# A change to a kernel

A Trainium2 kernel in raw Bass for eight cores. Each change is traced through the code before it is run; then its result is given, and at the end why.

## The inputs

From the reference program:

~~~python
kernel_name = 'mk_sandwich_d1_jaxref_1024_4b3356'
def setup_inputs(seed: int = 0):
    np.random.seed(seed)
    _w = jnp.asarray
    def _L0_attn_setup():
        import jax, jax.numpy as jnp
        import numpy as np
        B, S, D = (4, 2048, 1024)
        key = jax.random.key(seed)
        ks = jax.random.split(key, 7)
        s = 1.0 / np.sqrt(D)
        return {'x': jax.random.normal(ks[0], (B, S, D), dtype=jnp.float32), 'Wq': jax.random.normal(ks[1], (D, D), dtype=jnp.float32) * s, 'bq': jnp.zeros((D,), dtype=jnp.float32), 'Wk': jax.random.normal(ks[2], (D, D), dtype=jnp.float32) * s, 'bk': jnp.zeros((D,), dtype=jnp.float32), 'Wv': jax.random.normal(ks[3], (D, D), dtype=jnp.float32) * s, 'bv': jnp.zeros((D,), dtype=jnp.float32)}
    _L0_attn_in = _L0_attn_setup()
    def _L0_ffn_setup():
        import jax, jax.numpy as jnp
        import numpy as np
        from jax import lax
        DIM = 1024
        N_EXPERTS = 16
        TOPK = 4
        N_GROUPS = 4
        TOPK_GROUPS = 2
        ROUTE_SCALE = 1.0
        INTER = 512
        SHARED_INTER = 2 * INTER
        def _gate(x, gate_w):
            T = x.shape[0]
            logits = x @ gate_w.T
            scores = jax.nn.softmax(logits.astype(jnp.float32), axis=-1)
            original_scores = scores
            g = scores.reshape(T, N_GROUPS, N_EXPERTS // N_GROUPS)
            group_scores = g.max(axis=-1)
            _, gidx = lax.top_k(group_scores, TOPK_GROUPS)
            gmask = jnp.zeros_like(group_scores).at[jnp.arange(T)[:, None], gidx].set(1.0)
            masked = (g * gmask[..., None]).reshape(T, N_EXPERTS)
            _, indices = lax.top_k(masked, TOPK)
            weights = jnp.take_along_axis(original_scores, indices, axis=1)
            weights = weights * ROUTE_SCALE
            return (weights.astype(x.dtype), indices)
        key = jax.random.key(seed)
        ks = jax.random.split(key, 8)
        s = lambda fan_in: 1.0 / np.sqrt(fan_in)
        return {'x': jax.random.normal(ks[0], (2, 1024, DIM), dtype=jnp.float32), 'gate_w': jax.random.normal(ks[1], (N_EXPERTS, DIM), dtype=jnp.float32) * s(DIM), 'w1': jax.random.normal(ks[2], (N_EXPERTS, DIM, INTER), dtype=jnp.float32) * s(DIM), 'w2': jax.random.normal(ks[3], (N_EXPERTS, INTER, DIM), dtype=jnp.float32) * s(INTER), 'w3': jax.random.normal(ks[4], (N_EXPERTS, DIM, INTER), dtype=jnp.float32) * s(DIM), 'ws1': jax.random.normal(ks[5], (DIM, SHARED_INTER), dtype=jnp.float32) * s(DIM), 'ws2': jax.random.normal(ks[6], (SHARED_INTER, DIM), dtype=jnp.float32) * s(SHARED_INTER), 'ws3': jax.random.normal(ks[7], (DIM, SHARED_INTER), dtype=jnp.float32) * s(DIM)}
    _L0_ffn_in = _L0_ffn_setup()
    _d = {
        "L0_attn_x": _L0_attn_in["x"],
        "L0_attn_Wq": _L0_attn_in["Wq"],
        "L0_attn_bq": _L0_attn_in["bq"],
        "L0_attn_Wk": _L0_attn_in["Wk"],
        "L0_attn_bk": _L0_attn_in["bk"],
        "L0_attn_Wv": _L0_attn_in["Wv"],
        "L0_attn_bv": _L0_attn_in["bv"],
        "L0_ffn_gate_w": _L0_ffn_in["gate_w"],
        "L0_ffn_w1": _L0_ffn_in["w1"],
        "L0_ffn_w2": _L0_ffn_in["w2"],
        "L0_ffn_w3": _L0_ffn_in["w3"],
        "L0_ffn_ws1": _L0_ffn_in["ws1"],
        "L0_ffn_ws2": _L0_ffn_in["ws2"],
        "L0_ffn_ws3": _L0_ffn_in["ws3"],
    }
    _x0 = _d["L0_attn_x"]
    _d["L0_attn_x"] = jax.random.normal(jax.random.fold_in(jax.random.key(seed), 1), (16, 2048, 1024), dtype=_x0.dtype)
    del _x0
    return _d
~~~

## The kernel

This version passes the check below. Parts that the changes do not touch are left out, as marked.

~~~python
import numpy as np
import contextlib
import concourse.bass as bass
import concourse.mybir as mybir
from concourse.bass_utils import run_bass_kernel_spmd
F32 = mybir.dt.float32
BF16 = mybir.dt.bfloat16
I32 = mybir.dt.int32
U32 = mybir.dt.uint32
AF = mybir.ActivationFunctionType
ALU = mybir.AluOpType
AX = mybir.AxisListType
P = 128
D = 1024
DS = D // P
INTER = 512
NEXP = 16
TOPK = 4
EPS = 1e-5
NCORES = 8
NB = 2
S = 2048
TT = S // P
NT = NB * TT
NTOK = NB * S
CH = 512
NCH = S // CH
ISQ = 1.0 / 32.0
FAR = 4096
RT = (NTOK * TOPK - 256) // 256 + NEXP
NI = 2 * RT
NBLK = NTOK // 256
NA = 4
UNITS = [("A", k) for k in range(NA)] + [("R", i) for i in range(RT)] + [("B", k) for k in range(NA, NBLK)]
NU = len(UNITS)
FIRST_B = NA + RT
HALVES = [1 if kind == "R" else 2 for kind, _ in UNITS]
H0 = [sum(HALVES[:n]) for n in range(NU)]
PAIRS = []
# ... lines 40 to 44 left out
COMB = [2 * blk + q for _, blk, _ in PAIRS for q in range(2)]
def roots_at(p):
    turn, _, kind = PAIRS[p]
    return (turn, 2) if kind == "B" else (turn + 1, 1)
def norm_at(p):
    return roots_at(p + 1) if p + 1 < len(PAIRS) else (NU, 3)
class Chain:
    def __init__(self, eng, sem):
        self.eng = eng
        self.sem = sem
        self.n = 0
    def after(self, instruction):
        instruction.then_inc(self.sem, 1)
        self.n += 1
        self.eng.wait_ge(self.sem, self.n)
def y_bank(n, q, dh):
    c = 4 * n + 2 * q + dh
    return 5 + c % 2 if n < NA else 4 + c % 3
def y_before(n, q, dh):
    for c in range(4 * n + 2 * q + dh - 1, -1, -1):
        m, r = divmod(c, 4)
        if y_bank(m, r // 2, r % 2) == y_bank(n, q, dh):
            return m, r // 2, r % 2
    return None
def build():
    nc = bass.Bass("TRN2", target_bir_lowering=False, dynamic_dma_scratch_size=8192)
    x_in = nc.dram_tensor("x", [NTOK, D], F32, kind="ExternalInput").ap()
    Wq = nc.dram_tensor("Wq", [D, D], F32, kind="ExternalInput").ap()
    Wk = nc.dram_tensor("Wk", [D, D], F32, kind="ExternalInput").ap()
    Wv = nc.dram_tensor("Wv", [D, D], F32, kind="ExternalInput").ap()
    bqd = nc.dram_tensor("bq", [DS, P], F32, kind="ExternalInput").ap()
    bkd = nc.dram_tensor("bk", [DS, P], F32, kind="ExternalInput").ap()
    bvd = nc.dram_tensor("bv", [1, D], F32, kind="ExternalInput").ap()
    gate_w = nc.dram_tensor("gate_w", [NEXP, D], F32, kind="ExternalInput").ap()
    w1 = nc.dram_tensor("w1", [NEXP, D, INTER], F32, kind="ExternalInput").ap()
    w2 = nc.dram_tensor("w2", [NEXP, INTER, D], F32, kind="ExternalInput").ap()
    w3 = nc.dram_tensor("w3", [NEXP, D, INTER], F32, kind="ExternalInput").ap()
    ws1 = nc.dram_tensor("ws1", [D, 2 * INTER], F32, kind="ExternalInput").ap()
    ws2 = nc.dram_tensor("ws2", [2 * INTER, D], F32, kind="ExternalInput").ap()
    ws3 = nc.dram_tensor("ws3", [D, 2 * INTER], F32, kind="ExternalInput").ap()
    out_t = nc.dram_tensor("out", [NTOK, D], F32, kind="ExternalOutput").ap()
    x1d = nc.dram_tensor("x1d", [NTOK, D], F32, kind="Internal").ap()
    xn2d = nc.dram_tensor("xn2d", [NTOK, D], BF16, kind="Internal").ap()
    zd = nc.dram_tensor("zd", [NA * 256, D], F32, kind="Internal").ap()
    yd = nc.dram_tensor("yd", [RT * 256, D], F32, kind="Internal").ap()
    wb1 = nc.dram_tensor("wb1", [NEXP * P, 4096], BF16, kind="Internal").ap()
    wb3 = nc.dram_tensor("wb3", [NEXP * P, 4096], BF16, kind="Internal").ap()
    wb2 = nc.dram_tensor("wb2", [NEXP * P, 4096], BF16, kind="Internal").ap()
    with contextlib.ExitStack() as ctx:
        ent = ctx.enter_context
        def sb(name, cols, dt):
            return ent(nc.sbuf_tensor(name, [P, cols], dt))
        identb = sb("identb", P, BF16)
# ... lines 98 to 100 left out
        bq3 = sb("bq3", 24, BF16)
# ... lines 102 to 111 left out
        EK = sb("EK", NT * TOPK, F32)
        bvr = sb("bvr", D, F32)
        urep = sb("urep", D, BF16)
        XNB = sb("XNB", 2048, BF16)
        XS = sb("XS", 2048, F32)
        RA = sb("RA", 16384, F32)
        RV = sb("RV", 16384, BF16)
        RG = sb("RG", 8192, F32)
        RX = sb("RX", 16384, BF16)
        RM = sb("RM", 8192, BF16)
        RT_ = sb("RT", 8192, BF16)
        PS = ent(nc.psum_tensor("PS", [P, 4096], F32))
        def sem(name):
            return ent(nc.semaphore(name))
        def ring(name, n):
            return [sem(f"{name}{i}") for i in range(n)]
        d_small, d_wv, d_wq, d_wk = sem("d_small"), sem("d_wv"), sem("d_wq"), sem("d_wk")
# ... lines 129 to 133 left out
        t_setup, t_wvT, t_T, t_V, t_u, t_b, t_M, t_G = [sem("t_" + n) for n in ("setup", "wvT", "T", "V", "u", "b", "M", "G")]
        t_sc, t_av, t_gt, t_gm = [sem("t_" + n) for n in ("sc", "av", "gt", "gm")]
        t_x, t_h1, t_h3, t_y, t_p1, t_tot, t_oh = [sem("t_" + n) for n in ("x", "h1", "h3", "y", "p1", "tot", "oh")]
        v_own, v_bq, v_bG, v_st1, v_n1, v_r, v_V = [sem("v_" + n) for n in ("own", "bq", "bG", "st1", "n1", "r", "V")]
# ... lines 138 to 140 left out
        s_setup, s_wvT, s_sd1, s_xnT, s_u, s_M, s_G, s_exp = [sem("s_" + n) for n in ("setup", "wvT", "sd1", "xnT", "u", "M", "G", "exp")]
# ... lines 142 to 147 left out
        Wv_b, Wq_b, Wk_b = RAb[:, 0:8192], RAb[:, 8192:16384], RAb[:, 16384:24576]
        XS0 = RA[:, 12288:16384]
        Ab = RAb
        xnT, GT, V, M, WvT = RX, RGb, RV, RM, RT_
# ... lines 152 to 212 left out
        Y = [RA[:, 10240 + i * 1024:10240 + (i + 1) * 1024] for i in range(4)]
        Xg = [RT_[:, i * 2048:(i + 1) * 2048] for i in range(3)]
        XT = [XS[:].bitcast(BF16)[:, i * 2048:(i + 1) * 2048] for i in range(2)]
# ... lines 216 to 218 left out
        def bank(i, w=1):
            return PS[:, i * 512:(i + w) * 512]
        def bankb(i):
            return PS[:, i * 512:(i + 1) * 512].bitcast(BF16)
        def rows(t, i, n=P):
            return t[i * n:(i + 1) * n, :]
        def blocks(ap, a):
            return ap.rearrange("p (a t) -> p a t", a=a)
        def col(ap, i):
            return ap[:, i:i + 1]
        def mean(s):
            return lnm[:, 4 * s:4 * s + 1]
        def var(s):
            return lnm[:, 4 * s + 1:4 * s + 2]
        def rstd(s):
            return lnm[:, 4 * s + 2:4 * s + 3]
        def mrstd(s):
            return lnm[:, 4 * s + 3:4 * s + 4]
        def xnb(gti):
            if gti < TT:
                return xnb0[:, gti * D:(gti + 1) * D]
            return XNB[:, (gti % 2) * D:(gti % 2 + 1) * D]
        def xs(gti):
            if gti < TT:
                return XS0[:, (gti % 4) * D:(gti % 4 + 1) * D]
            return XS[:, (gti % 2) * D:(gti % 2 + 1) * D]
        def xs_landed(eng, gti):
            if gti < TT:
                eng.wait_ge(d_x0[gti % 4], 16 * (gti // 4 + 1))
            else:
                eng.wait_ge(d_x1[gti % 2], 16 * ((gti - TT) // 2 + 1))
        def y_evicted(eng, n, q, dh):
            kind, i = UNITS[n]
            if kind == "A":
                eng.wait_ge(s_y, 4 * n + 2 * q + dh + 1)
            elif kind == "R" and dh == 0:
                eng.wait_ge(s_y, 4 * NA + 2 * i + q + 1)
            elif kind == "R":
                eng.wait_ge(v_y, 2 * i + q + 1)
            else:
                eng.wait_ge(v_z, 4 * (n - FIRST_B) + 2 * q + dh + 1)
        def xg_landed(eng, n):
            routed = UNITS[n][0] == "R"
            turns = [m for m in range(n % 3, n + 1, 3) if (UNITS[m][0] == "R") == routed]
            eng.wait_ge((d_xg if routed else d_xs)[n % 3], 32 * len(turns))
        def all_stored(eng):
            for i in range(4):
                eng.wait_ge(d_y[i], 16 * len([m for m in range(2 * FIRST_B) if m % 4 == i]))
        @block.sync
        def _(q):
# ... lines 269 to 280 left out
            def load_residual(i):
                q.dma_start(out=xr[i % 4], in_=rows(x_in, i)).then_inc(d_xr[i % 4], 16)
            def store_xn2(i):
                q.wait_ge(g_xb, i + 1)
                q.dma_start(out=rows(xn2d, i), in_=xn2b[i % 2]).then_inc(d_xns[i % 2], 16)
            for b in range(NB):
# ... lines 287 to 289 left out
                for kb in range(TT):
# ... lines 291 to 302 left out
                    if b == 1 and kb == 3:
                        q.wait_ge(t_V, NT)
                        for k in range(2):
                            q.wait_ge(d_xns[k], 16 * (TT // 2))
# ... lines 307 to 311 left out
            def load_rows(n):
                q.wait_ge(t_x, 2 * (n - 3) + 2)
                for k in range(2):
                    q.wait_ge(d_xns[k], 16 * (NT // 2))
                for h in range(2):
                    q.dma_start(out=Xg[n % 3][:, h * D:(h + 1) * D],
                                in_=rows(xn2d, 2 * UNITS[n][1] + h)).then_inc(d_xs[n % 3], 16)
            def store_y(n):
                kind, i = UNITS[n]
                for h in range(2):
                    m = 2 * n + h
                    if kind == "A":
                        q.wait_ge(s_y, 4 * n + 2 * h + 2)
                        dst = rows(zd, 2 * i + h)
                    else:
                        q.wait_ge(s_y, 4 * NA + 2 * i + h + 1)
                        q.wait_ge(v_y, 2 * i + h + 1)
                        dst = rows(yd, 2 * i + h)
                    q.dma_start(out=dst, in_=Y[m % 4]).then_inc(d_y[m % 4], 16)
            for n in range(FIRST_B):
                if 3 <= n + 2 < NA or n + 2 >= FIRST_B:
# ... lines 333 to 336 left out
            def finish(pair):
                for h in range(2):
                    c = 2 * pair + h
                    q.wait_ge(g_o, c + 1)
                    q.dma_start(out=rows(out_t, COMB[c]), in_=x1l[c % 4]).then_inc(d_out[c % 4], 16)
# ... lines 342 to 353 left out
                        if c >= 4:
                            q.wait_ge(g_o, c - 3)
                        q.dma_start(out=acc[c % 4], in_=rows(zd, COMB[c])).then_inc(d_z[c % 4], 16)
                if pair >= 1:
                    finish(pair - 1)
            finish(len(PAIRS) - 1)
            for i in range(4):
                q.wait_ge(d_out[i], 16 * NT // 4)
        @block.gpsimd
        def _(g):
            own = Chain(g, g_own)
            last_w, last_x, last_y = g.to_reg(NEXP * P - 1), g.to_reg(NTOK - 1), g.to_reg(RT * 256 - 1)
            for h in range(2):
                g.dma_start(out=blocks(Wv_b, DS)[:, 4 * h:4 * h + 4, :],
                            in_=Wv[512 * h:512 * h + 512, :].rearrange("(a p) d -> p a d", p=P)).then_inc(d_wv, 16)
            g.memset(identb[:], 0.0)
            g.memset(identf[:], 0.0)
            g.memset(epsc[:], EPS)
            own.after(g.iota(smx[:, 0:16].bitcast(I32), pattern=[[1, 16]], base=0, channel_multiplier=0))
            own.after(g.tensor_copy(iota16[:], smx[:, 0:16].bitcast(I32)))
            own.after(g.iota(smx[:, 0:1].bitcast(I32), pattern=[[1, 1]], base=0, channel_multiplier=1))
            g.tensor_copy(pcol[:], smx[:, 0:1].bitcast(I32))
            g.affine_select(out=identb[:], in_=identb[:], compare_op=ALU.not_equal,
                            fill=1.0, base=0, pattern=[[-1, P]], channel_multiplier=1)
            g.affine_select(out=identf[:], in_=identf[:], compare_op=ALU.not_equal,
                            fill=1.0, base=0, pattern=[[-1, P]], channel_multiplier=1).then_inc(g_const, 1)
            for W, dst, landed in ((Wq, Wq_b, d_wq), (Wk, Wk_b, d_wk)):
                for h in range(2):
                    g.dma_start(out=blocks(dst, DS)[:, 4 * h:4 * h + 4, :],
                                in_=W[512 * h:512 * h + 512, :].rearrange("(a p) d -> p a d", p=P)).then_inc(landed, 16)
            def convert(k):
                e, piece = divmod(k, 3)
                if k >= 4:
                    g.wait_ge(d_cast[k % 4], 16 * (k // 4))
                src, dst, na = ((w1, wb1, 8), (w3, wb3, 8), (w2, wb2, 4))[piece]
                g.dma_start(out=rows(dst, e).rearrange("p (a i) -> p a i", a=na),
                            in_=src[e].rearrange("(a p) i -> p a i", p=P)).then_inc(d_cast[k % 4], 16)
            turns = iter(range(3 * NEXP))
            def convert_next(ready, value):
                g.wait_ge(ready, value)
                convert(next(turns))
            for j in (1, 6, 11):
                convert_next(t_M, j)
            for b in range(NB):
                if b == 1:
                    for j in (1, 4, 7, 10, 13):
                        convert_next(t_V, TT + j)
                for j in (1, 6, 11, 16, 21, 26):
                    convert_next(t_G, b * NCH * DS + j)
                for j in (1, 2, 4, 5, 7, 8, 10, 11, 13, 14, 15):
                    convert_next(t_sc, b * TT + j)
                if b == 1:
                    g.wait_ge(v_n1, NT)
                    g.memset(Lt, 1.0)
                    g.memset(onesb, 1.0)
# ... lines 409 to 413 left out
                    g.wait_ge(t_G, 2 * NCH * DS)
                    for W, dst, na in ((ws1, SW1, 8), (ws3, SW3, 8), (ws2, SW2, 8)):
                        for h in range(2):
                            g.dma_start(out=blocks(dst[:, 0:8192], na)[:, 4 * h:4 * h + 4, :],
                                        in_=W[512 * h:512 * h + 512, :].rearrange("(a p) d -> p a d", p=P)
                                        ).then_inc(d_sw, 16)
                for kb in range(TT):
# ... lines 421 to 424 left out
                    g.tensor_copy(xn2b[kb % 2], tb[kb % 2]).then_inc(g_xb, 1)
                    if b == 0 and kb in (1, 4, 7, 10, 13, 15):
                        convert(next(turns))
            assert next(turns, None) is None
            def load_w(dst, src, i, landed):
                g.indirect_dma_start(out=dst, out_offset=None, in_=src,
                                     in_offset=bass.IndirectOffsetOnAxis(ap=col(widx, i), axis=0),
                                     bounds_check=last_w, oob_is_err=False).then_inc(landed, 16)
            def gather_x(n):
                i = UNITS[n][1]
                g.wait_ge(t_x, 2 * (n - 3) + 2)
                for h in range(2):
                    g.indirect_dma_start(out=Xg[n % 3][:, h * D:(h + 1) * D], out_offset=None, in_=xn2d,
                                         in_offset=bass.IndirectOffsetOnAxis(ap=col(lidx, 2 * i + h), axis=0),
                                         bounds_check=last_x, oob_is_err=False).then_inc(d_xg[n % 3], 16)
# ... lines 440 to 466 left out
            def gather_y(c):
                if c >= 2:
                    g.wait_ge(v_c, c - 1)
                for k in range(TOPK):
                    g.indirect_dma_start(out=yg[c % 2][:, k * D:(k + 1) * D], out_offset=None, in_=yd,
                                         in_offset=bass.IndirectOffsetOnAxis(ap=col(posi, 4 * COMB[c] + k), axis=0),
                                         bounds_check=last_y, oob_is_err=False).then_inc(d_yg[c % 2], 16)
            def add_x1(c):
                g.wait_ge(s_nrm, c + 1)
                g.wait_ge(d_x1l[c % 4], 16 * (c // 4 + 1))
                g.tensor_tensor(out=x1l[c % 4], in0=acc[c % 4], in1=x1l[c % 4], op=ALU.add).then_inc(g_o, 1)
# ... lines 478 to 483 left out
            for c in range(NT - 4, NT):
                add_x1(c)
        @block.tensor
        def _(t):
            t.wait_ge(d_small, 64)
            t.wait_ge(g_const, 1)
            t.transpose(bank(7)[:, 0:8], RA[0:DS, 12288:12288 + P], identf[0:DS, 0:DS])
            t.transpose(bank(7)[:, 8:16], RA[0:DS, 13312:13312 + P], identf[0:DS, 0:DS])
            for j in range(DS):
                ins = t.transpose(bank(7)[:, 16 + j * 16:32 + j * 16], RA[0:NEXP, 14336 + j * P:14336 + (j + 1) * P],
                                  identf[0:NEXP, 0:NEXP])
            ins.then_inc(t_setup, 1)
            t.wait_ge(d_wv, 32)
            for dt in range(DS):
                if dt == 0:
                    t.wait_ge(s_setup, 1)
                if dt >= 2:
                    t.wait_ge(s_wvT, dt - 1)
                for a in range(DS):
                    ins = t.transpose(bankb(6 + dt % 2)[:, a * P:(a + 1) * P],
                                      Wv_b[:, a * D + dt * P:a * D + (dt + 1) * P], identb[:])
                ins.then_inc(t_wvT, 1)
            def rows_T(gti):
                t.wait_ge(v_n1, gti + 1)
                if gti < TT:
                    if gti < 2:
                        t.wait_ge(s_wvT, 7 + gti)
                    else:
                        t.wait_ge(s_xnT, gti - 1)
                else:
                    t.wait_ge(s_xnT, gti)
                pb = 6 + gti % 2 if gti < TT else 7
                for a in range(DS):
                    ins = t.transpose(bankb(pb)[:, a * P:(a + 1) * P], xnb(gti)[:, a * P:(a + 1) * P], identb[:])
                ins.then_inc(t_T, 1)
            def values(gti):
                tile = gti % TT
                t.wait_ge(s_xnT, gti + 1)
                if gti == 0:
                    t.wait_ge(s_wvT, DS)
                if gti >= 2:
                    t.wait_ge(v_V, gti - 1)
                if tile < 2 and gti >= TT:
                    t.wait_ge(v_x1, gti - 1)
                for eh in range(2):
                    for dt in range(DS):
                        ins = t.matmul(bank(2 * (gti % 2) + eh), xnT[:, dt * S + tile * P:dt * S + (tile + 1) * P],
                                       WvT[:, dt * D + eh * 512:dt * D + (eh + 1) * 512],
                                       start=(dt == 0), stop=(dt == DS - 1))
                ins.then_inc(t_V, 1)
            def project(b):
                for cc in range(NCH):
                    for j in range(DS):
                        k = (b * NCH + cc) * DS + j
                        if k >= 2:
                            t.wait_ge(s_G, k - 1)
                        if k < 2:
                            t.wait_ge(s_M, 16)
                            t.wait_ge(s_xnT, TT)
                        if b == 1 and cc == 0 and j < 2:
                            t.wait_ge(s_xfT, TT)
                        for dt in range(DS):
                            ins = t.matmul(bank(4 + k % 2), M[:, dt * D + j * P:dt * D + (j + 1) * P],
                                           xnT[:, dt * S + cc * CH:dt * S + (cc + 1) * CH],
                                           start=(dt == 0), stop=(dt == DS - 1))
                        ins.then_inc(t_G, 1)
            def scores(b):
                for qb in range(TT):
                    i = b * TT + qb
                    if qb == 0:
                        t.wait_ge(s_G, (b + 1) * NCH * DS)
                        t.wait_ge(v_V, (b + 1) * TT)
                    if qb >= 2:
                        t.wait_ge(s_exp, i - 1)
                    if b == 1 and qb == 1:
                        t.wait_ge(s_lg, TT)
                    for kc in range(4):
                        for dt in range(DS):
                            ins = t.matmul(bank(4 * (qb % 2) + kc), GT[:, dt * S + qb * P:dt * S + (qb + 1) * P],
                                           xnT[:, dt * S + kc * CH:dt * S + (kc + 1) * CH],
                                           start=(dt == 0), stop=(dt == DS - 1))
                    ins.then_inc(t_sc, 1)
            def attend(b, kb):
# ... lines 567 to 579 left out
            def gate_T(i):
                t.wait_ge(s_xn2, i + 1)
                if i >= 1:
                    t.wait_ge(s_xfT, i)
                for a in range(DS):
                    ins = t.transpose(bank(4 + a // 4)[:, (a % 4) * P:(a % 4 + 1) * P],
                                      tb[i % 2][:, a * P:(a + 1) * P], identf[:])
                ins.then_inc(t_gt, 1)
            def gate_mm(i):
                t.wait_ge(s_xfT, i + 1)
                if i >= 1:
                    t.wait_ge(s_lg, i)
                for a in range(DS):
                    ins = t.matmul(bank(6)[:, 0:NEXP], xfT[:, a * P:(a + 1) * P],
                                   gwT[:, a * NEXP:(a + 1) * NEXP], start=(a == 0), stop=(a == DS - 1))
                ins.then_inc(t_gm, 1)
            def attend_all(b):
                for kb in range(TT):
                    i = b * TT + kb
                    attend(b, kb)
                    if b == 0 and kb >= 1:
                        rows_T(TT + kb - 1)
                    if kb >= 2:
                        gate_T(i - 2)
                    if kb >= 3:
                        gate_mm(i - 3)
                if b == 0:
                    rows_T(NT - 1)
            rows_T(0)
            rows_T(1)
            for gti in range(TT):
                if gti + 2 < TT:
                    rows_T(gti + 2)
                values(gti)
            t.wait_ge(d_wq, 32)
            t.wait_ge(v_bq, 1)
            for h in range(2):
                for a in range(DS):
                    ins = t.matmul(bank(4 + h), bkb[:, a * P:(a + 1) * P], Wq_b[:, a * D + h * 512:a * D + (h + 1) * 512],
                                   start=(a == 0), stop=(a == DS - 1))
            ins.then_inc(t_u, 1)
            t.wait_ge(d_wk, 32)
            t.wait_ge(s_xnT, TT)
            for j in range(DS):
                for a in range(DS):
                    ins = t.matmul(bank(6)[:, 3 * j:3 * j + 3], Wk_b[:, a * D + j * P:a * D + (j + 1) * P],
                                   bq3[:, 3 * a:3 * a + 3], start=(a == 0), stop=(a == DS - 1))
            ins.then_inc(t_b, 1)
            for i in range(DS):
                for h in range(2):
                    k = 2 * i + h
                    if k == 0:
                        t.wait_ge(s_u, 1)
                    if k >= 2:
                        t.wait_ge(s_M, k - 1)
                    for a in range(DS):
                        ins = t.matmul(bank(4 + k % 2), Wq_b[:, a * D + i * P:a * D + (i + 1) * P],
                                       Wk_b[:, a * D + h * 512:a * D + (h + 1) * 512],
                                       start=(a == 0), stop=(a == DS - 1))
                    ins.then_inc(t_M, 1)
            project(0)
            scores(0)
            attend_all(0)
            for gti in range(TT, NT):
                values(gti)
                if gti == TT + 2:
                    gate_T(14)
                    gate_mm(13)
                if gti == TT + 4:
                    gate_T(15)
                    gate_mm(14)
                if gti == TT + 6:
                    gate_mm(15)
# ... lines 653 to 655 left out
            def unit_T(n, q):
                kind, i = UNITS[n]
                xg_landed(t, n)
                if n == 0 and q == 0:
                    t.wait_ge(s_xnT, NT)
                if 2 * n + q >= 1:
                    t.wait_ge(s_xT, 2 * n + q)
                for a in range(DS):
                    ins = t.transpose(bankb(7)[:, a * P:(a + 1) * P], Xg[n % 3][:, q * D + a * P:q * D + (a + 1) * P], identb[:])
                ins.then_inc(t_x, 1)
            def hidden(n, hf, first):
                kind, i = UNITS[n]
                hh = H0[n] + hf
                if kind == "R":
                    t.wait_ge(d_w1 if first else d_w3, 16 * (i + 1))
                elif n == 0 and hf == 0:
                    t.wait_ge(d_sw, 96)
                if hf == 0 and first:
                    t.wait_ge(s_xT, 2 * n + 2)
                W = (W1 if first else W3) if kind == "R" else (SW1 if first else SW3)
                wide = INTER if kind == "R" else 2 * INTER
                for j in range(2):
                    if hh >= 1 and first:
                        t.wait_ge(s_silu, 2 * (hh - 1) + j + 1)
                    elif hh >= 1:
# ... lines 681 to 690 left out
            def down(n):
# ... lines 692 to 695 left out
                W = W2 if kind == "R" else SW2
# ... lines 697 to 711 left out
            def slots(tt):
                t.wait_ge(v_I, tt + 1)
                for k in range(4):
                    ins = t.matmul(bank(4)[:, 0:2 * NI], Jb[tt % 2][:, k * P:(k + 1) * P],
                                   I2[tt % 2][:, k * 2 * NI:(k + 1) * 2 * NI],
                                   start=(tt == 0 and k == 0), stop=(tt == NT - 1 and k == 3))
                ins.then_inc(t_oh, 1)
# ... lines 719 to 759 left out
        def _(s):
            s.wait_ge(t_setup, 1)
            s.copy(bqk[:], bank(7)[:, 0:16])
            s.copy(gwT[:], bank(7)[:, 16:144]).then_inc(s_setup, 1)
            def sd(slot, ready, done, n=1):
                s.wait_ge(*ready)
                if n == 1:
                    s.activation(rstd(slot), var(slot), AF.Sqrt, bias=col(epsc, 0)).then_inc(done, 1)
                else:
                    v4 = lnm[:, 4 * slot:4 * (slot + n)].rearrange("p (s c) -> p s c", c=4)
                    s.activation(v4[:, :, 2:3], v4[:, :, 1:2], AF.Sqrt, bias=col(epsc, 0)).then_inc(done, 1)
            def take_xnT(gti):
                tile = gti % TT
                s.wait_ge(t_T, gti + 1)
                pb = 6 + gti % 2 if gti < TT else 7
                s.copy(blocks(xnT[:], DS)[:, :, tile * P:(tile + 1) * P], blocks(bankb(pb), DS)).then_inc(s_xnT, 1)
            def take_G(b):
                for cc in range(NCH):
                    for j in range(DS):
                        k = (b * NCH + cc) * DS + j
                        s.wait_ge(t_G, k + 1)
                        if k == 0:
                            s.wait_ge(v_bG, 1)
                            s.wait_ge(v_r, TT)
                        if b == 1 and cc == 0 and j == 0:
                            s.wait_ge(t_gm, TT)
                            for h in range(4):
                                s.wait_ge(d_x1s[h], 16 * (TT // 4))
                            for h in range(2):
                                s.wait_ge(d_xns[h], 16 * (TT // 2))
                        s.activation(GT[:, j * S + cc * CH:j * S + (cc + 1) * CH], bank(4 + k % 2), AF.Identity,
                                     bias=col(bG, j), scale=1.0).then_inc(s_G, 1)
            def soft(b):
                for qb in range(TT):
                    i = b * TT + qb
                    s.wait_ge(v_nb, i + 1)
                    if b == 0 and qb == 0:
                        s.wait_ge(t_M, 16)
                    s.activation(Ab[:, qb * S:(qb + 1) * S], bank(4 * (qb % 2), 4), AF.Exp,
                                 bias=col(smx, 8 + i % 2), scale=ISQ, accum_out=col(smx, 4 + i % 2)).then_inc(s_exp, 1)
            def take_xfT(i):
                s.wait_ge(t_gt, i + 1)
                if i >= 1:
                    s.wait_ge(t_gm, i)
                s.copy(xfT[:, 0:512], bank(4))
                s.copy(xfT[:, 512:1024], bank(5)).then_inc(s_xfT, 1)
            def take_logits(i):
                s.wait_ge(t_gm, i + 1)
                s.copy(Sc[:, i * NEXP:(i + 1) * NEXP], bank(6)[:, 0:NEXP]).then_inc(s_lg, 1)
            def normalize(i):
                sd(4 + i % 2, (v_stb, i + 1), s_sdb)
                s.wait_ge(v_mb, i + 1)
                if i >= 2:
                    s.wait_ge(t_gt, i - 1)
                    s.wait_ge(g_xb, i - 1)
                s.activation(tb[i % 2], xr[i % 4], AF.Identity, bias=mrstd(4 + i % 2),
                             scale=rstd(4 + i % 2)).then_inc(s_xn2, 1)
            def attended(b):
                if b == 0:
                    sd(0, (v_st1, TT + 1), s_sd1)
                for kb in range(TT):
                    i = b * TT + kb
                    if kb >= 1:
                        normalize(i - 1)
                    sd(2 + kb % 2, (v_sta, i + 1), s_sda)
                    if b == 0 and kb >= 1:
                        take_xnT(TT + kb - 1)
                    if kb >= 2:
                        take_xfT(i - 2)
                    if kb >= 3:
                        take_logits(i - 3)
                    if b == 0 and kb + 1 < TT:
                        sd((kb + 1) % 2, (v_st1, TT + kb + 2), s_sd1)
                normalize(b * TT + TT - 1)
                if b == 0:
                    take_xnT(NT - 1)
            sd(0, (v_st1, 1), s_sd1)
            sd(1, (v_st1, 2), s_sd1)
            for dt in range(DS):
                s.wait_ge(t_wvT, dt + 1)
                s.copy(WvT[:, dt * D:(dt + 1) * D], bankb(6 + dt % 2)).then_inc(s_wvT, 1)
            for gti in range(TT):
                take_xnT(gti)
                if gti + 2 < TT:
                    sd(gti % 2, (v_st1, gti + 3), s_sd1)
            s.wait_ge(t_u, 1)
            s.copy(urep[:], bank(4, 2)).then_inc(s_u, 1)
            for k in range(16):
                s.wait_ge(t_M, k + 1)
                s.copy(M[:, k * 512:(k + 1) * 512], bank(4 + k % 2)).then_inc(s_M, 1)
            take_G(0)
            soft(0)
            attended(0)
            take_xfT(14)
            take_logits(13)
            take_xfT(15)
            take_logits(14)
            take_logits(15)
            s.wait_ge(v_lmax, 1)
            s.activation(Sc[:, 0:256], Sc[:, 0:256], AF.Exp).then_inc(s_lexp, 1)
            take_G(1)
            soft(1)
            attended(1)
            def take_XT(n, q):
                s.wait_ge(t_x, 2 * n + q + 1)
                if n >= 2:
                    s.wait_ge(t_h3, 2 * (H0[n - 2] + HALVES[n - 2]))
                s.copy(blocks(XT[n % 2], DS)[:, :, q * P:(q + 1) * P], blocks(bankb(7), DS)).then_inc(s_xT, 1)
            def silus(n, hf):
                hh = H0[n] + hf
                for j in range(2):
                    s.wait_ge(t_h1, 2 * hh + j + 1)
                    if hh >= 2:
                        s.wait_ge(v_mul, 2 * (hh - 2) + j + 1)
                    s.activation(silu[hh % 2][:, j * 512:(j + 1) * 512], bank(j), AF.Silu).then_inc(s_silu, 1)
            def take_y(n):
                kind, i = UNITS[n]
                for q in range(2):
                    m = 2 * n + q
                    for dh in range(2 if kind == "A" else 1):
                        s.wait_ge(t_y, 4 * n + 2 * q + dh + 1)
                        if m >= 4:
                            s.wait_ge(d_y[m % 4], 16 * (m // 4))
                        s.copy(Y[m % 4][:, dh * 512:(dh + 1) * 512], bank(y_bank(n, q, dh))).then_inc(s_y, 1)
            def combined(n, half):
                for p in range(len(PAIRS)):
                    c = 2 * p
                    if roots_at(p) == (n, half):
                        sd(6 + c % 4, (v_stc, c + 2), s_sdc, 2)
                for p in range(len(PAIRS)):
                    if norm_at(p) == (n, half):
                        for c in (2 * p, 2 * p + 1):
                            s.wait_ge(v_mc, c + 1)
                            s.activation(acc[c % 4], acc[c % 4], AF.Identity, bias=mrstd(6 + c % 4),
                                         scale=rstd(6 + c % 4)).then_inc(s_nrm, 1)
            take_XT(0, 0)
            take_XT(0, 1)
            for n in range(NU):
                if n + 1 < NU and n != NA - 1:
                    take_XT(n + 1, 0)
                silus(n, 0)
# ... lines 901 to 924 left out
        def _(v):
            own = Chain(v, v_own)
            def stats(slot, src, done):
                v.bn_stats(lnb[:, 12 * slot:12 * slot + 6], src[:, 0:512])
                own.after(v.bn_stats(lnb[:, 12 * slot + 6:12 * slot + 12], src[:, 512:1024]))
                v.bn_aggr(lnm[:, 4 * slot:4 * slot + 2], lnb[:, 12 * slot:12 * slot + 12]).then_inc(done, 1)
            def inverse(slot, ready):
                v.wait_ge(*ready)
                own.after(v.reciprocal(rstd(slot), rstd(slot)))
                return v.tensor_scalar(out=mrstd(slot), in0=mean(slot), scalar1=rstd(slot), scalar2=-1.0,
                                       op0=ALU.mult, op1=ALU.mult)
            def stats1(gti):
                xs_landed(v, gti)
                stats(gti % 2, xs(gti), v_st1)
            def norm1(gti):
                own.after(inverse(gti % 2, (s_sd1, gti + 1)))
                if gti >= TT + 2:
                    v.wait_ge(t_T, gti - 1)
                v.tensor_scalar(out=xnb(gti), in0=xs(gti), scalar1=rstd(gti % 2), scalar2=mrstd(gti % 2),
                                op0=ALU.mult, op1=ALU.add).then_inc(v_n1, 1)
            def key_share(gti):
                v.wait_ge(v_n1, gti + 1)
                if gti >= 1:
                    v.wait_ge(v_r, gti)
                out = junk if gti < TT else xs(gti).bitcast(BF16)[:, 0:D]
                v.scalar_tensor_tensor(out=out, in0=xnb(gti), scalar=1.0, in1=urep[:], op0=ALU.mult, op1=ALU.mult,
                                       accum_out=col(rq, gti)).then_inc(v_r, 1)
            def take_V(gti):
                tile = gti % TT
                v.wait_ge(t_V, gti + 1)
                if gti == 0:
                    v.wait_ge(d_small, 64)
                v.tensor_tensor(out=V[:, tile * D:(tile + 1) * D], in0=bank(2 * (gti % 2), 2), in1=bvr[:],
                                op=ALU.add).then_inc(v_V, 1)
            def peak(i):
                nm, t1, nb = col(smx, i % 2), col(smx, 2 + i % 2), col(smx, 8 + i % 2)
                v.wait_ge(t_sc, i + 1)
                own.after(v.reduce_max(nm, bank(4 * (i % 2), 4), axis=AX.X, negate=True))
                own.after(v.tensor_tensor(out=t1, in0=nm, in1=col(rq, i), op=ALU.subtract))
                v.tensor_scalar(out=nb, in0=t1, scalar1=col(rq, i), scalar2=ISQ, op0=ALU.add, op1=ALU.mult).then_inc(v_nb, 1)
            def scale_V(i):
                tile = i % TT
                v.wait_ge(s_exp, i + 1)
                own.after(v.reciprocal(col(smx, 6 + i % 2), col(smx, 4 + i % 2)))
                v.tensor_scalar(out=V[:, tile * D:(tile + 1) * D], in0=V[:, tile * D:(tile + 1) * D],
                                scalar1=col(smx, 6 + i % 2), scalar2=None, op0=ALU.mult).then_inc(v_vs, 1)
            def soft(b):
                for qb in range(TT):
                    peak(b * TT + qb)
                    if qb >= 1:
                        scale_V(b * TT + qb - 1)
                scale_V(b * TT + TT - 1)
            def attended(i):
                bk = 2 * (i % 2)
                own.after(v.reciprocal(rstd(2 + i % 2), rstd(2 + i % 2)))
                v.tensor_scalar(out=col(nma, i), in0=mean(2 + i % 2), scalar1=rstd(2 + i % 2), scalar2=None, op0=ALU.mult)
                v.wait_ge(d_xr[i % 4], 16 * (i // 4 + 1))
                v.scalar_tensor_tensor(out=xr[i % 4], in0=bank(bk, 2), scalar=rstd(2 + i % 2), in1=xr[i % 4],
                                       op0=ALU.mult, op1=ALU.add).then_inc(v_x1, 1)
                v.wait_ge(v_x1, i + 1)
                stats(4 + i % 2, xr[i % 4], v_stb)
# ... lines 986 to 1093 left out
            def owners():
                c79 = cmp79.rearrange("p (i e) -> p i e", e=NEXP)
                own.after(v.tensor_tensor(out=c79, in0=end_e.rearrange("p (o e) -> p o e", o=1).to_broadcast([P, RT, NEXP]),
                                          in1=iota158[:, 0:RT].rearrange("p (i o) -> p i o", o=1).to_broadcast([P, RT, NEXP]),
                                          op=ALU.is_le))
                own.after(v.tensor_reduce(out=eti, in_=c79, axis=AX.X, op=ALU.add))
                own.after(v.tensor_scalar(out=eti, in0=eti, scalar1=float(NEXP - 1), scalar2=None, op0=ALU.min))
                v.memset(wif[:, 0:1], 0.0)
                own.after(v.tensor_tensor(out=wif[:, 1:RT], in0=eti[:, 1:RT], in1=eti[:, 0:RT - 1], op=ALU.is_equal))
                own.after(v.tensor_scalar(out=wif, in0=wif, scalar1=float(FAR), scalar2=col(pcol, 0), op0=ALU.mult, op1=ALU.add))
                own.after(v.scalar_tensor_tensor(out=wif, in0=eti, scalar=float(P), in1=wif, op0=ALU.mult, op1=ALU.add))
                own.after(v.tensor_copy(widx, wif))
# ... lines 1106 to 1127 left out
            def lists():
                v.wait_ge(t_oh, NT)
                own.after(v.tensor_copy(lof, bank(4)[:, 0:NI]))
                v.scalar_tensor_tensor(out=lidx, in0=bank(4)[:, NI:2 * NI], scalar=float(P), in1=lof,
                                       op0=ALU.mult, op1=ALU.add).then_inc(v_idx, 1)
            def weights():
                wf = w4.rearrange("p (t k) -> p k t", k=4)
                for k in range(4):
                    own.after(v.tensor_tensor(out=ptmp.rearrange(e_t, e=NEXP), in0=eq[k].rearrange(e_t, e=NEXP),
                                              in1=Sc[:].rearrange("p (t e) -> p e t", e=NEXP), op=ALU.mult))
                    ins = v.tensor_reduce(out=wf[:, k:k + 1, :].rearrange("p o t -> p (o t)"),
                                          in_=ptmp.rearrange("p (e t) -> p t e", e=NEXP), axis=AX.X, op=ALU.add)
                    if k < 3:
                        own.after(ins)
                ins.then_inc(v_idx, 1)
                v.wait_ge(v_idx, 2)
            def muls(n, hf):
                hh = H0[n] + hf
                for j in range(2):
                    v.wait_ge(t_h3, 2 * hh + j + 1)
                    v.wait_ge(s_silu, 2 * hh + j + 1)
                    if n >= 2:
                        v.wait_ge(t_y, 4 * (n - 1))
                    v.tensor_tensor(out=ab[n % 2][:, hf * 1024 + j * 512:hf * 1024 + (j + 1) * 512],
                                    in0=silu[hh % 2][:, j * 512:(j + 1) * 512], in1=bank(2 + j), op=ALU.mult).then_inc(v_mul, 1)
            def take_y(n):
                for q in range(2):
                    m = 2 * n + q
                    v.wait_ge(t_y, 4 * n + 2 * q + 2)
                    v.wait_ge(d_y[m % 4], 16 * (m // 4))
                    v.tensor_copy(Y[m % 4][:, 512:1024], bank(y_bank(n, q, 1))).then_inc(v_y, 1)
            def wk(c, k):
                return col(w4, 4 * COMB[c] + k)
            def combine_first(c, n):
# ... lines 1162 to 1166 left out
                if kind == "A":
                    v.wait_ge(d_z[c % 4], 16 * len([k for k in range(c + 1) if k % 4 == c % 4 and PAIRS[k // 2][2] == "A"]))
                    own.after(v.scalar_tensor_tensor(out=a, in0=y[:, 0:D], scalar=wk(c, 0), in1=a, op0=ALU.mult, op1=ALU.add))
                else:
# ... lines 1171 to 1175 left out
            def combine_rest(c, n):
                a, y = acc[c % 4], yg[c % 2]
                if UNITS[n][0] == "B":
                    v.wait_ge(v_z, 4 * (n - FIRST_B) + 2 * (c % 2) + 2)
                for k in (1, 2):
                    own.after(v.scalar_tensor_tensor(out=a, in0=y[:, k * D:(k + 1) * D], scalar=wk(c, k), in1=a,
                                                     op0=ALU.mult, op1=ALU.add))
                v.scalar_tensor_tensor(out=a, in0=y[:, 3 * D:4 * D], scalar=wk(c, 3), in1=a,
                                       op0=ALU.mult, op1=ALU.add).then_inc(v_c, 1)
                v.wait_ge(v_c, c + 1)
                stats(6 + c % 4, a, v_stc)
            def combine_inverse(pair):
                for h in range(2):
                    c = 2 * pair + h
                    own.after(inverse(6 + c % 4, (s_sdc, pair + 1)))
                    v.tensor_tensor(out=mrstd(6 + c % 4), in0=mrstd(6 + c % 4), in1=col(nma, COMB[c]),
                                    op=ALU.subtract).then_inc(v_mc, 1)
            v.wait_ge(s_setup, 1)
            b3 = bq3[:].rearrange("p (a c) -> p a c", c=3)
            bqc = bqk[:, 0:8].rearrange("p (a c) -> p a c", c=1)
            v.wait_ge(g_const, 1)
            left = smx[:, 0:8].rearrange("p (a c) -> p a c", c=1)
            own.after(v.tensor_copy(b3[:, :, 0:1], bqc))
            own.after(v.tensor_tensor(out=left, in0=bqc, in1=b3[:, :, 0:1], op=ALU.subtract))
            own.after(v.tensor_copy(b3[:, :, 1:2], left))
            own.after(v.tensor_tensor(out=left, in0=left, in1=b3[:, :, 1:2], op=ALU.subtract))
            v.tensor_copy(b3[:, :, 2:3], left)
            v.tensor_copy(bkb.rearrange("p (a j) -> p a j", a=DS),
                          bqk[:, 8:16].rearrange("p (a c) -> p a c", c=1).to_broadcast([P, DS, P])).then_inc(v_bq, 1)
            stats1(0)
            stats1(1)
            for gti in range(TT):
                norm1(gti)
                if gti + 2 < TT:
                    stats1(gti + 2)
                if gti >= 2:
                    take_V(gti - 2)
            take_V(TT - 2)
            take_V(TT - 1)
            v.wait_ge(s_u, 1)
            for gti in range(TT):
                key_share(gti)
            v.wait_ge(t_b, 1)
            v.tensor_reduce(out=bG[:], in_=bank(6)[:, 0:24].rearrange("p (j c) -> p j c", c=3), axis=AX.X,
                            op=ALU.add).then_inc(v_bG, 1)
            soft(0)
            residuals(0)
            for gti in range(TT, NT):
                take_V(gti)
            choose(0)
            soft(1)
# ... lines 1227 to 1256 left out
            for n in range(FIRST_B, NU + 1):
                for p, (turn, _, kind) in enumerate(PAIRS):
                    if turn == n and kind == "B":
                        combine_first(2 * p, n - 1)
                        combine_first(2 * p + 1, n - 1)
# ... lines 1262 to 1302 left out
~~~

## The check

Each version is built for the chip and then run in the instruction-level simulator with its race detector on. The run must end, and the outputs must be finite and agree with the reference within bounds. A version can fail by a data race, a semaphore race, a deadlock, NaN or inf, wrong values, a read of memory that it has not written, or a refusal by the build. The simulator fills memory that was never written with NaN and refuses most reads of bytes that still belong to an earlier tile.

## Change 1, to the kernel above

~~~diff
--- before.py
+++ after.py
@@ -363,9 +363,10 @@
         def _(g):
             own = Chain(g, g_own)
             last_w, last_x, last_y = g.to_reg(NEXP * P - 1), g.to_reg(NTOK - 1), g.to_reg(RT * 256 - 1)
-            for h in range(2):
-                g.dma_start(out=blocks(Wv_b, DS)[:, 4 * h:4 * h + 4, :],
-                            in_=Wv[512 * h:512 * h + 512, :].rearrange("(a p) d -> p a d", p=P)).then_inc(d_wv, 16)
+            for W, dst, landed in ((Wq, Wq_b, d_wq), (Wk, Wk_b, d_wk), (Wv, Wv_b, d_wv)):
+                for h in range(2):
+                    g.dma_start(out=blocks(dst, DS)[:, 4 * h:4 * h + 4, :],
+                                in_=W[512 * h:512 * h + 512, :].rearrange("(a p) d -> p a d", p=P)).then_inc(landed, 16)
             g.memset(identb[:], 0.0)
             g.memset(identf[:], 0.0)
             g.memset(epsc[:], EPS)
@@ -377,10 +378,6 @@
                             fill=1.0, base=0, pattern=[[-1, P]], channel_multiplier=1)
             g.affine_select(out=identf[:], in_=identf[:], compare_op=ALU.not_equal,
                             fill=1.0, base=0, pattern=[[-1, P]], channel_multiplier=1).then_inc(g_const, 1)
-            for W, dst, landed in ((Wq, Wq_b, d_wq), (Wk, Wk_b, d_wk)):
-                for h in range(2):
-                    g.dma_start(out=blocks(dst, DS)[:, 4 * h:4 * h + 4, :],
-                                in_=W[512 * h:512 * h + 512, :].rearrange("(a p) d -> p a d", p=P)).then_inc(landed, 16)
             def convert(k):
                 e, piece = divmod(k, 3)
                 if k >= 4:
@@ -392,8 +389,8 @@
             def convert_next(ready, value):
                 g.wait_ge(ready, value)
                 convert(next(turns))
-            for j in (1, 6, 11):
-                convert_next(t_M, j)
+            for j in (10, 13, 16):
+                convert_next(t_V, j)
             for b in range(NB):
                 if b == 1:
                     for j in (1, 4, 7, 10, 13):
@@ -493,16 +490,6 @@
                 ins = t.transpose(bank(7)[:, 16 + j * 16:32 + j * 16], RA[0:NEXP, 14336 + j * P:14336 + (j + 1) * P],
                                   identf[0:NEXP, 0:NEXP])
             ins.then_inc(t_setup, 1)
-            t.wait_ge(d_wv, 32)
-            for dt in range(DS):
-                if dt == 0:
-                    t.wait_ge(s_setup, 1)
-                if dt >= 2:
-                    t.wait_ge(s_wvT, dt - 1)
-                for a in range(DS):
-                    ins = t.transpose(bankb(6 + dt % 2)[:, a * P:(a + 1) * P],
-                                      Wv_b[:, a * D + dt * P:a * D + (dt + 1) * P], identb[:])
-                ins.then_inc(t_wvT, 1)
             def rows_T(gti):
                 t.wait_ge(v_n1, gti + 1)
                 if gti < TT:
@@ -605,12 +592,6 @@
                         gate_mm(i - 3)
                 if b == 0:
                     rows_T(NT - 1)
-            rows_T(0)
-            rows_T(1)
-            for gti in range(TT):
-                if gti + 2 < TT:
-                    rows_T(gti + 2)
-                values(gti)
             t.wait_ge(d_wq, 32)
             t.wait_ge(v_bq, 1)
             for h in range(2):
@@ -619,12 +600,6 @@
                                    start=(a == 0), stop=(a == DS - 1))
             ins.then_inc(t_u, 1)
             t.wait_ge(d_wk, 32)
-            t.wait_ge(s_xnT, TT)
-            for j in range(DS):
-                for a in range(DS):
-                    ins = t.matmul(bank(6)[:, 3 * j:3 * j + 3], Wk_b[:, a * D + j * P:a * D + (j + 1) * P],
-                                   bq3[:, 3 * a:3 * a + 3], start=(a == 0), stop=(a == DS - 1))
-            ins.then_inc(t_b, 1)
             for i in range(DS):
                 for h in range(2):
                     k = 2 * i + h
@@ -637,6 +612,28 @@
                                        Wk_b[:, a * D + h * 512:a * D + (h + 1) * 512],
                                        start=(a == 0), stop=(a == DS - 1))
                     ins.then_inc(t_M, 1)
+            t.wait_ge(d_wv, 32)
+            for dt in range(DS):
+                if dt == 0:
+                    t.wait_ge(s_setup, 1)
+                if dt >= 2:
+                    t.wait_ge(s_wvT, dt - 1)
+                for a in range(DS):
+                    ins = t.transpose(bankb(6 + dt % 2)[:, a * P:(a + 1) * P],
+                                      Wv_b[:, a * D + dt * P:a * D + (dt + 1) * P], identb[:])
+                ins.then_inc(t_wvT, 1)
+            rows_T(0)
+            rows_T(1)
+            for gti in range(TT):
+                if gti + 2 < TT:
+                    rows_T(gti + 2)
+                values(gti)
+            t.wait_ge(s_xnT, TT)
+            for j in range(DS):
+                for a in range(DS):
+                    ins = t.matmul(bank(6)[:, 3 * j:3 * j + 3], Wk_b[:, a * D + j * P:a * D + (j + 1) * P],
+                                   bq3[:, 3 * a:3 * a + 3], start=(a == 0), stop=(a == DS - 1))
+            ins.then_inc(t_b, 1)
             project(0)
             scores(0)
             attend_all(0)
@@ -833,20 +830,22 @@
                 normalize(b * TT + TT - 1)
                 if b == 0:
                     take_xnT(NT - 1)
-            sd(0, (v_st1, 1), s_sd1)
-            sd(1, (v_st1, 2), s_sd1)
+            for gti in range(8):
+                sd(gti % 2, (v_st1, gti + 1), s_sd1)
+            s.wait_ge(t_u, 1)
+            s.copy(urep[:], bank(4, 2)).then_inc(s_u, 1)
+            for k in range(16):
+                s.wait_ge(t_M, k + 1)
+                s.copy(M[:, k * 512:(k + 1) * 512], bank(4 + k % 2)).then_inc(s_M, 1)
+                if k % 4 == 3 and k < 12:
+                    sd((8 + k // 4) % 2, (v_st1, 9 + k // 4), s_sd1)
             for dt in range(DS):
                 s.wait_ge(t_wvT, dt + 1)
                 s.copy(WvT[:, dt * D:(dt + 1) * D], bankb(6 + dt % 2)).then_inc(s_wvT, 1)
             for gti in range(TT):
                 take_xnT(gti)
-                if gti + 2 < TT:
-                    sd(gti % 2, (v_st1, gti + 3), s_sd1)
-            s.wait_ge(t_u, 1)
-            s.copy(urep[:], bank(4, 2)).then_inc(s_u, 1)
-            for k in range(16):
-                s.wait_ge(t_M, k + 1)
-                s.copy(M[:, k * 512:(k + 1) * 512], bank(4 + k % 2)).then_inc(s_M, 1)
+                if 1 <= gti < 6:
+                    sd((gti + 10) % 2, (v_st1, gti + 11), s_sd1)
             take_G(0)
             soft(0)
             attended(0)
@@ -1208,10 +1207,10 @@
                 norm1(gti)
                 if gti + 2 < TT:
                     stats1(gti + 2)
-                if gti >= 2:
-                    take_V(gti - 2)
-            take_V(TT - 2)
-            take_V(TT - 1)
+                if gti >= 8:
+                    take_V(gti - 8)
+            for gti in range(TT - 8, TT):
+                take_V(gti)
             v.wait_ge(s_u, 1)
             for gti in range(TT):
                 key_share(gti)
~~~

### Trace

1. The hunks, in order.
 - GpSimd, first: six weight DMAs are issued at the start in the order Wq, Wk, Wv; semaphores d_wq, d_wk, d_wv; destinations Wq_b, Wk_b, Wv_b in RA.
 - GpSimd, second: the old later loop for Wq and Wk is removed.
 - GpSimd, third: the first three `convert_next` calls wait on t_V at 10, 13, 16 instead of t_M at 1, 6, 11.
 - Tensor: the Wv transposes (banks 6, 7), the first `rows_T`/`values` loop (banks 6, 7, 0–3) and the t_b block (bank 6) move behind the t_u block and the M block (banks 4, 5). The wait on s_xnT moves with t_b.
 - Scalar: eight `sd` calls come first, then urep, then M with three `sd` calls inside, then WvT, then `take_xnT` with five `sd` calls.
 - Vector: `take_V` lags `norm1` by 8 instead of 2, with the last eight after the loop.

2. The weight loads. Wv_b is RAb 0:8192, Wq_b 8192:16384, Wk_b 16384:24576. In fp32 columns of RA these end at 12288, where XS0 and the small inputs (`RA[0:DS, 12288:...]`) begin. The three destinations are disjoint from each other and from XS0. Each semaphore gets 2 × 16 and is awaited at 32, so only full completion of both DMAs satisfies it; the Trainium skill (DMA: Bandwidth & Descriptors) says that only the full count means the data landed. The fp32 to bf16 cast stays on GpSimd. The memsets and iota that follow touch none of these bytes.

3. Tensor start. The setup transposes write bank 7. Then t_u waits `d_wq, 32` and `v_bq, 1`; v_bq needs s_setup and g_const, neither of which depends on moved work. Banks 4 and 5 have no earlier user. M with k=0 waits `s_u, 1`, which covers both banks 4 and 5, since urep is `bank(4, 2)`. From k=2 the wait is s_M ≥ k−1; k=15 waits s_M 14, the copy of k=13, same bank 5. `d_wk, 32` still stands before the M block.

4. Does M or urep, written earlier, overwrite something still live? urep is its own allocation and its readers wait on s_u. M is RM. The aliases on the omitted lines 152–212 (xnb0, junk, bkb) cannot be read. bkb is read by t_u, which completes before t_M 1, and MATMULs complete in program order per the skill's TensorE page; M's first copy waits t_M 1. A 16-tile xnb0 needs 16384 bf16 columns, and RM holds 8192. junk is written by `key_share`, which ran beside the M copies already. No printed name places an early reader inside RM.

5. Wv transposes after M. dt=0 waits s_setup 1, so bank 7 has been read before dt=1 writes it. dt=2..7 wait s_wvT 1..6, the copy two back in the same bank. `rows_T(0)` on bank 6 waits s_wvT 7 (dt=6) and `rows_T(1)` on bank 7 waits 8. WvT is complete before `values(0)` through `s_wvT, DS`.

6. Count of `sd` on the scalar engine. gti 0..7 first. Then k=3: slot 0, v_st1 9; k=7: slot 1, v_st1 10; k=11: slot 0, v_st1 11. Then after take_xnT 1..5: slots 1,0,1,0,1 with v_st1 12..16. The total is 8+3+5 = 16, with each slot equal to gti%2. The next call in `attended(0)` uses v_st1 17, so the sequence lines up and s_sd1 values match norm1's `gti + 1`.

7. Is there a cycle through the first eight `sd` calls? sd(0) and sd(1) need the two opening stats. norm1(0) then stats1(2) releases sd(2), and so on; sd(7) needs stats1(7), behind norm1(5), which needs s_sd1 6. No `take_V` stands before iteration 8, so Vector reaches norm1(7) and stats1(9) without Tensor. The visible XS0 side has four slots; the sync loads are on lines left out.

8. The middle. At k=3 sd(8) has stats1(8), done after norm1(6). At k=7 sd(9) has stats1(9). At k=11 sd(10) needs stats1(10), which follows norm1(8), itself needing s_sd1 9 from k=3. Within iteration 8, stats1(10) is issued before take_V(0), so sd(10) does not need t_V. Vector then blocks on t_V 1, while Scalar continues through M and WvT.

9. From take_V(0) on. Tensor runs rows_T(0), rows_T(1), rows_T(2) (v_n1 3, s_xnT 1), then values(0) with s_xnT 1. Scalar has done take_xnT(0) and take_xnT(1) by then without any `sd` between. sd(11) follows take_xnT(1) and needs stats1(11), in iteration 9 after take_V(0): satisfied by values(0). In general sd(g+10) after take_xnT(g) needs take_V(g−1); values(g−1) stands behind rows_T(g+1), which waits s_xnT g, already given. For g=5: sd(15) needs stats1(15), behind take_V(4) and norm1(13), which needs s_sd1 14 from g=4. The loop closes without a cycle.

10. The end of that loop. values(g) waits v_V ≥ g−1. values(9) needs take_V(7), in iteration 15; norm1(15) needs s_sd1 16, given after take_xnT(5). Then take_V(8..15) run after the loop, and take_V(8..13) feed values(10..15). In all, 8 + 8 take_V calls cover tiles 0..15 once each. Banks 2·(g%2) are reused only after the take_V two back.

11. The t_b block. It writes bank 6, last used by rows_T(14), and waits `s_xnT, TT`. bq3 was covered by the earlier v_bq wait. Vector reads bank 6 after t_b 1, behind the 16 key_share calls; urep is ready through s_u 1. `take_G(0)` waits v_bG 1 and v_r 16 at k=0. project's k<2 waits `s_M, 16` and `s_xnT, TT`, protecting banks 4 and 5. scores reaches bank 6 at qb=1 only after s_G 32.

12. Weights overwritten by Ab. `soft(0)` still waits `t_M, 16`, which no longer covers the Wv_b reads or the t_b reads of Wk_b. Is Ab racing with them? Scalar itself waited `t_wvT, 8` in the WvT loop, before Ab[:, 0:8192] is written. For Wk_b, take_G(0) waited v_bG 1, which Vector gives only after t_b 1. Both reads are ordered ahead on other waits. XS0 is also ordered: its last norm1 precedes t_T 16 and take_xnT(15) on Scalar.

13. slot reuse in lnm. stats1(g+2) follows norm1(g) on Vector, and sd(g+2) waits its v_st1, so rstd is not replaced while norm1(g) still needs it. Batching the `sd` calls does not change that relation.

14. The conversions. t_V reaches 16 before `project`, so waits at 10, 13, 16 are met and nothing earlier needs GpSimd. Three turns are consumed, as before, so `assert next(turns, None) is None` still holds. They move DRAM to the wb tensors only.

15. Forecast: no fault is found on the printed lines. The riskiest access is the Ab write over Wk_b with t_b now behind M; `s.wait_ge(v_bG, 1)` closes it. What remains is the unseen sync waits and aliases. The version is expected to pass.

Verdict before the run: it passes the check (chance of passing: 88 in 100).

### Result

The version passed the check. It also gave the right result on a Trainium2 chip.

## Why change 1 passed

A near version deadlocked:

~~~text
DeadlockException: Deadlock detected!
simulate(): machine quiescent with 5 timeline(s) still parked — deadlock:
  Core 0: PE waits for DVE, DVE waits for ACT, ACT waits for PE.
  Core 0: PE is stuck at I-2612 (EventSemaphore, just before kernel.py:517): v_V (Sem177) is 0 and must be >= 1. DVE I-21846 (TensorTensor, kernel.py:954) would add 1, but comes 24 instructions after I-21822, where DVE is stuck; 31 more instructions would add to it.
[cut]
~~~

From that version to this one:

~~~diff
--- before.py
+++ after.py
@@ -831,6 +831,6 @@
                 if b == 0:
                     take_xnT(NT - 1)
-            sd(0, (v_st1, 1), s_sd1)
-            sd(1, (v_st1, 2), s_sd1)
+            for gti in range(8):
+                sd(gti % 2, (v_st1, gti + 1), s_sd1)
             s.wait_ge(t_u, 1)
             s.copy(urep[:], bank(4, 2)).then_inc(s_u, 1)
@@ -838,4 +838,6 @@
                 s.wait_ge(t_M, k + 1)
                 s.copy(M[:, k * 512:(k + 1) * 512], bank(4 + k % 2)).then_inc(s_M, 1)
+                if k % 4 == 3 and k < 12:
+                    sd((8 + k // 4) % 2, (v_st1, 9 + k // 4), s_sd1)
             for dt in range(DS):
                 s.wait_ge(t_wvT, dt + 1)
@@ -843,6 +845,6 @@
             for gti in range(TT):
                 take_xnT(gti)
-                if gti + 2 < TT:
-                    sd(gti % 2, (v_st1, gti + 3), s_sd1)
+                if 1 <= gti < 6:
+                    sd((gti + 10) % 2, (v_st1, gti + 11), s_sd1)
             take_G(0)
             soft(0)
~~~

The weak point is Vector's lag. It must finish `norm1(8)` before `take_V(0)`, while Tensor stops at `values(2)` on `t.wait_ge(v_V, gti - 1)`, that is 1. `norm1(8)` needs s_sd1 9. The changed Scalar code gives eight through `for gti in range(8):` and the ninth at k=3 under `if k % 4 == 3 and k < 12:`, before any `take_xnT`. So `take_V(0)` can run. After that, each `sd` for tile gti+10 follows `take_xnT(gti)` and needs only `take_V(gti - 1)`, whose `values(gti - 1)` comes after `rows_T(gti + 1)`.

The near version gave sd(0), sd(1) and then sd(gti+2) after each `take_xnT(gti)`. Tensor had issued `rows_T(4)` before it parked in `values(2)`, so t_T stood at 5. Scalar stopped in `take_xnT(5)` with s_sd1 at 7. Vector stopped where `inverse` waits in `norm1(7)`, which needs 8. The message does not print that wait, but it puts the first `take_V` addition 24 instructions after the stop, and the code gives 24 from that wait to the addition of `take_V(0)` when each wait counts as one instruction. The message states the cycle PE, DVE, ACT with v_V 0 and 1 required. The deciding rule, that each queue's later increment stays behind its parked wait, comes from the code and the message.

The trace in hindsight. The forecast was right. Steps 7 to 10 decided it, by checking that the early `sd` calls feed `norm1(8)` without `take_V`. One false detail is in step 9: "norm1(13), which needs s_sd1 14 from g=4". The fourteenth `sd` is sd(13), from `take_xnT(3)`, so g=3; g=4 gives the fifteenth. The conclusion stands. The other counts, among them 16 `sd` calls, 16 `take_V` calls and s_sd1 9 at k=3, recount correctly. Step 4 rested partly on left-out aliases and step 7 on left-out sync loads. The passing check found no fault in either in the simulator, and the chip gave the right result.

To carry over. When one engine's consumer is delayed by several tiles, count how many producer increments it needs before its first release, and check that the feeding engine gives them all before any wait that depends on that release.
